# A change to a kernel

A Trainium2 kernel in raw Bass. Each change is traced through the code before it is run; then its result is given, and at the end why.

## The inputs

From the reference program:

~~~python
kernel_name = 'mk_recurrent_d1_jaxref_r8_0afde5'
~~~

The reference program's inputs, by name, type and shape:

~~~text
L0_attn_x: float32 [32, 256, 128]
L0_attn_ln1_w: float32 [128]
L0_attn_ln1_b: float32 [128]
L0_attn_ln2_w: float32 [128]
L0_attn_ln2_b: float32 [128]
L0_attn_time_decay: float32 [128]
L0_attn_time_first: float32 [128]
L0_attn_tmk: float32 [128]
L0_attn_tmv: float32 [128]
L0_attn_tmr: float32 [128]
L0_attn_att_kw: float32 [128, 128]
L0_attn_att_vw: float32 [128, 128]
L0_attn_att_rw: float32 [128, 128]
L0_attn_att_ow: float32 [128, 128]
L0_attn_f_tmk: float32 [128]
L0_attn_f_tmr: float32 [128]
L0_attn_f_kw: float32 [512, 128]
L0_attn_f_rw: float32 [128, 128]
L0_attn_f_vw: float32 [128, 512]
L0_ffn_gate_w: float32 [8, 128]
L0_ffn_shared_gate: float32 [256, 128]
L0_ffn_shared_up: float32 [256, 128]
L0_ffn_shared_down: float32 [128, 256]
L0_ffn_r_gate: float32 [8, 256, 128]
L0_ffn_r_up: float32 [8, 256, 128]
L0_ffn_r_down: float32 [8, 128, 256]
~~~

## The kernel

This version passes the check below. Parts that the changes do not touch are left out, as marked.

~~~python
import concourse.bass as bass
from concourse import mybir
from contextlib import ExitStack
BATCH, SEQ, CH = 32, 256, 128
TOKENS = BATCH * SEQ
P = 128
CHUNK = 512
BPC = CHUNK // SEQ
TPC = CHUNK // P
CHUNKS = TOKENS // CHUNK
TILES = TOKENS // P
FFN = 512
FQ = FFN // P
# ... lines 14 to 52 stand in the diff
    first, places = 8 * E_STEP + E_PLACE, 8 * (CHUNKS - 1 - E_STEP) - E_PLACE
    for slot in slots[:2]:
        put(first, *slot)
    slots = slots[2:]
    for n, slot in enumerate(slots):
        put(first + n * places // len(slots), *slot)
    for c in range(7):
        put(8 * (CHUNKS - 1) + 1 + c, "Z", c)
    for c in range(7, 15):
        put(8 * CHUNKS + c - 7, "Z", c)
    put(8 * CHUNKS + 8, "Z", 15)
    put(8 * CHUNKS + 9, "Z", 16)
    return steps
PLAN = plan()
def program(nc, x, vecs, cst, att_w, f_kw, f_vw, gate_w, sh_up, sh_dn, ex_w, out):
    f32, i32 = mybir.dt.float32, mybir.dt.int32
    ALU, ACT, AX = mybir.AluOpType, mybir.ActivationFunctionType, mybir.AxisListType
    xs_dram = nc.dram_tensor("tokens_by_expert", [XTILES * P, XROW], f32, kind="Internal").ap()
    routed_dram = nc.dram_tensor("routed_out", [TOKENS, CH], f32, kind="Internal").ap()
    ctx = ExitStack()
    with ctx:
        def sb(name, width, dt=f32):
            return ctx.enter_context(nc.sbuf_tensor(name, [P, width], dt))
        def sem(name):
            return ctx.enter_context(nc.semaphore(name))
        def bank(name):
            return ctx.enter_context(nc.psum_tensor(name, [P, CHUNK], f32))
        XN = sb("xn", TILES * XROW)
        XT = sb("xt", TOKENS)
        VEC = sb("vectors", 12)
        CST = sb("consts", NCST)
        ATT = sb("att", 5 * CH)
        FKW = sb("fkw", FFN)
        FVW = sb("fvw", FQ * CH)
        GW = sb("gw", EXPERTS)
        SUP = sb("sup", 2 * EF)
        SDN = sb("sdn", EQ * CH)
        PAD = sb("pad_row", XROW)
        R2 = sb("r2", TILES)
# ... lines 92 to 98 stand in the diff
        NM, NB, SD = (sb(n, TILES) for n in ("nm", "nb", "sd"))
        MX, POSF, SC = sb("mx", TILES), sb("posf", TILES), sb("sc", TILES)
        RT = sb("rt", 8 * EXPERTS)
        Z1, D1 = sb("z1", CHUNK), sb("d1", CHUNK)
        H1 = sb("h1", BPC * (SEQ + 1))
        XK, XV, XR = sb("xk", CHUNK), sb("xv", CHUNK), sb("xr", CHUNK)
# ... lines 105 to 107 left out
        DN, TV = sb("den_num", 2 * CHUNK), sb("tanh_d_and_value", 2 * CHUNK)
        (DEN, NUM), (TT, N2) = ((t[:, 0:CHUNK], t[:, CHUNK:2 * CHUNK]) for t in (DN, TV))
        DD, LQ = sb("dd", CHUNK), sb("lq", CHUNK)
        TR, RW = sb("tr", CHUNK), sb("rw", CHUNK)
        X2, Z2 = sb("x2", CHUNK), sb("z2", CHUNK)
        BS2, MV2, SM2 = sb("x2_bs", TPC * 6), sb("x2_mv", TPC * 2), sb("x2_sm", 3 * TPC)
        H2 = sb("h2", BPC * (SEQ + 1))
        D2, XK2, XR2 = sb("d2", CHUNK), sb("xk2", CHUNK), sb("xr2", CHUNK)
        TF, UU = sb("tf", CHUNK), D2
        RK = sb("rk", 2 * CHUNK)
        KK = sb("kk", FQ * CHUNK)
        TG = [sb(f"tg{q}", CHUNK) for q in range(EQ)]
        HS = [sb(f"hs{u}", EQ * CHUNK) for u in range(2)]
        XS = [sb(f"xs{u}", XROW) for u in range(NXS)]
        EW = [sb(f"ew{u}", EXW) for u in range(NEW)]
        XHS = sb("xh", NXH * (P + CH))
        XH = [XHS[:, u * (P + CH):(u + 1) * (P + CH)] for u in range(NXH)]
        CAND, OH, CUM = (XHS[:, k * TILES * EXPERTS:(k + 1) * TILES * EXPERTS] for k in range(3))
        PX = [sb(f"px{u}", EF) for u in range(2)]
        HX = [sb(f"hx{u}", EF) for u in range(NHX)]
        SH = [EW[c][:, 0:CHUNK] for c in range(HELD)]
        RR = [EW[u][:, 0:CHUNK] for u in range(4)]
        BK, BV = bank("bank_k"), bank("bank_v")
        FA, FB = bank("bank_fa"), bank("bank_fb")
        BO = bank("bank_out")
        RING = [bank(f"bank_ring{u}") for u in range(3)]
        GU, BX = RING[0:2], RING[2]
        s_w = sem("vectors_constants_router_loaded")
        s_wa = sem("attention_and_shared_weights_loaded")
        s_fill = sem("xs_dram_filled")
        s_pad = sem("pad_row_made")
        s_init = sem("constants_made")
# ... lines 140 to 146 stand in the diff
        s_r2 = sem("r2")
        s_w0, s_w1 = sem("decay_exp"), sem("decay_negated")
        s_lg, s_rt, s_oh, s_rm = sem("logits"), sem("routing_chain"), sem("routing_side_chain"), sem("routing_prefix")
        s_sc = sem("scores_made")
        s_sct = [sem(f"rows_of_chunk{c}_scattered") for c in range(CHUNKS)]
        s_held = sem("held_results_moved")
        s_z1, s_z1t, s_h1, s_d1, s_mix = sem("z1"), sem("z1_transposed"), sem("h1"), sem("d1"), sem("mixed")
# ... lines 154 to 156 left out
        s_ev, s_aa, s_bb, s_n2 = sem("ev"), sem("aa"), sem("bb"), sem("n2")
# ... lines 158 to 165 left out
        s_kv, s_u, s_s = sem("kv"), sem("u"), sem("s")
        s_sg, s_tg, s_su, s_hs = sem("sh_gate"), sem("sh_silu"), sem("sh_up"), sem("sh_h")
        s_sd, s_sh = sem("sh_down"), sem("sh_out")
        s_xs = [sem(f"xs_loaded{u}") for u in range(NXS)]
        s_ew = [sem(f"expert_weights_loaded{u}") for u in range(NEW)]
        s_xsc, s_bx, s_xh = sem("xs_scaled"), sem("x_transposed_and_down"), sem("xh_copied")
        s_gu, s_px, s_hx, s_dn = sem("gate_up"), sem("x_gated"), sem("x_h"), sem("x_down")
        s_yo = [sem(f"y_scattered{u}") for u in range(NXH)]
# ... lines 174 to 181 left out
        def tiles(ap):
            return ap.rearrange("p (j c) -> p j c", j=TPC)
# ... lines 184 to 191 left out
        def part(t, c, w):
            return t[:, c * w:(c + 1) * w]
        rows_of_xn = XN[:, :].rearrange("p (n c) -> p n c", c=XROW)
        def xn(c):
            return rows_of_xn[:, c * TPC:(c + 1) * TPC, 0:CH]
        def xn_tile(t):
# ... lines 198 to 211 stand in the diff
        def sent(n):
            return sum(1 for m in range(2, n) if m % NXH == n % NXH)
        def ring(k):
            return RING[k % 3]
        def transposed(eng, t):
            if t < 4:
                eng.wait_ge(s_bx, t + 1)
            else:
                eng.wait_ge(s_dn, t - 3)
        block = ctx.enter_context(nc.Block())
        def settle(eng):
            eng.sem_inc(s_settled, 1)
# ... lines 224 to 232 stand in the diff
            sp.dma_start(xs_dram.rearrange("(n p) c -> p n c", p=P),
                         PAD[:, :].unsqueeze(1).to_broadcast([P, XTILES, XROW])).then_inc(s_fill, 16)
            sp.dma_start(out[0:ADDED * CHUNK, :], x[0:ADDED * CHUNK, :]).then_inc(s_pre, 16)
            def load_rows(n):
                if n >= NXS:
                    m = n - NXS + 2
                    sp.wait_ge(s_yo[m % NXH], 16 * (sent(m) + 1))
                sp.dma_start(XS[n % NXS][:, :], xs_dram[n * P:(n + 1) * P, :]).then_inc(s_xs[n % NXS], 16)
            def load_weights(n):
                if n >= NEW:
                    sp.wait_ge(s_dn, n - NEW + 1)
                e = nc.sync.value_load(ET[0:1, n:n + 1], min_val=0, max_val=EXPERTS - 1)
                sp.dma_start(EW[n % NEW][:, :], ex_w[bass.ds(e * P, P), :]).then_inc(s_ew[n % NEW], 16)
            sp.wait_ge(s_rt, RT_DONE)
            sp.wait_ge(s_held, HELD)
            for n in range(NEW):
                load_weights(n)
            for c in range(CHUNKS):
                sp.wait_ge(s_sct[c], 16 * TPC)
            for n in range(NEW + AHEAD):
                load_rows(n)
            for n in range(NEW, XTILES):
                load_weights(n)
                if n + AHEAD < XTILES:
                    load_rows(n + AHEAD)
            def load_final_routed(c):
                if c >= 4:
                    sp.wait_ge(s_fy, c - 3)
                sp.dma_start(tiles(RR[c % 4]), rows(routed_dram, c)).then_inc(s_fr_in[c % 4], 16)
            def store(c):
                sp.wait_ge(s_fo, c - ADDED + 1)
                sp.dma_start(rows(out, c), xn(c)).then_inc(s_last, 16)
            sp.wait_ge(s_xn, CHUNKS)
            for c in range(ADDED, CHUNKS):
                sp.dma_start(tiles(XI[c % 4][:, :]), rows(x, c)).then_inc(s_fx[c % 4], 16)
            for u in range(NXH):
                sp.wait_ge(s_yo[u], 16 * sum(1 for m in range(2, XTILES + 2) if m % NXH == u))
            for c in range(CHUNKS):
                load_final_routed(c)
            for c in range(ADDED, CHUNKS):
                store(c)
            for u in range(4):
                sp.wait_ge(s_out[u], 16 * (ADDED // 4))
            sp.wait_ge(s_last, 16 * (CHUNKS - ADDED))
        @block.tensor
# ... lines 278 to 308 stand in the diff
            def z1_transpose(c):
                pe.wait_ge(s_z1, c + 1)
                if c > 0:
                    pe.wait_ge(s_d, c)
                for j in range(TPC):
                    last = nc.tensor.transpose(part(BK, j, P), part(Z1, j, P), ident)
# ... lines 315 to 321 stand in the diff
                    pe.wait_ge(s_n2, c)
                nc.tensor.matmul(BV[:, :], part(ATT, 1, CH), XV[:, :], start=True, stop=True).then_inc(s_v, 1)
            def receptance(c):
                pe.wait_ge(s_mix, 3 * c + 3)
                if c > 1:
# ... lines 327 to 341 stand in the diff
            def z2_transpose(c):
                pe.wait_ge(s_z2, TPC * c + TPC)
                for j in range(TPC):
                    last = nc.tensor.transpose(part(FB, j, P), part(Z2, j, P), ident)
                last.then_inc(s_z2t, 1)
            def ffn_receptance(c):
                pe.wait_ge(s_mix2, 2 * c + 1)
                for j in range(TPC):
                    last = nc.tensor.matmul(part(FB, j, CH), part(XR2, j, P), part(ATT, 4, CH), start=True, stop=True)
                last.then_inc(s_fr, 1)
            def ffn_key(c, q):
                if q == 0:
                    pe.wait_ge(s_mix2, 2 * c + 2)
                    pe.wait_ge(s_tr, min(c + 2, CHUNKS))
                elif q == 1:
                    pe.wait_ge(s_tf, c + 1)
                else:
                    pe.wait_ge(s_rk, 4 * c + q - 1)
                nc.tensor.matmul((FA, FB)[q % 2][:, :], part(FKW, q, P), XK2[:, :], start=True, stop=True)\
                  .then_inc(s_fk, 1)
# ... lines 362 to 370 stand in the diff
                    for j in range(TPC):
                        last = nc.tensor.matmul(part(BO, j, CH), KK[:, q * CHUNK + j * P:q * CHUNK + (j + 1) * P],
                                                part(FVW, q, CH), start=(q + j == 0), stop=(q + j == FQ + TPC - 2))
                last.then_inc(s_kv, 1)
            def shared_down(m):
                pe.wait_ge(s_hs, 2 * m + 2)
                b, h = ring(5 * (m + 1) + 2), HS[m % 2]
                for j in range(TPC):
                    for q in range(EQ):
                        last = nc.tensor.matmul(part(b, j, CH), h[:, q * CHUNK + j * P:q * CHUNK + (j + 1) * P],
                                                part(SDN, q, CH), start=(q == 0), stop=(q == EQ - 1))
                last.then_inc(s_sd, 1)
            def shared_part(m, q):
                if q == 0:
                    if m > 1:
                        pe.wait_ge(s_sh, m - 1)
                    pe.wait_ge(s_xt, m + 1)
                else:
                    pe.wait_ge(s_tg, 2 * m + 1)
                nc.tensor.matmul(ring(5 * m + 3 * q)[:, :], part(SUP, q, P), part(XT, m, CHUNK), start=True, stop=True)\
                  .then_inc(s_sg, 1)
                if q == 1:
                    pe.wait_ge(s_hs, 2 * m + 1)
                elif m > 0:
                    pe.wait_ge(s_tg, 2 * m)
                nc.tensor.matmul(ring(5 * m + 3 * q + 1)[:, :], part(SUP, EQ + q, P), part(XT, m, CHUNK),
                                 start=True, stop=True).then_inc(s_su, 1)
                if q == 0 and m > 0:
                    shared_down(m - 1)
            def expert_slot(n):
                if n == -2:
                    pe.wait_ge(s_hs, 2 * EARLY)
                    pe.wait_ge(s_sh, EARLY)
                    pe.wait_ge(s_rt, RT_PLACED)
                if 0 <= n < XTILES:
                    pe.wait_ge(s_xh, n + 1)
                    pe.wait_ge(s_ew[n % NEW], 16 * (n // NEW + 1))
                    if n >= 2:
                        pe.wait_ge(s_hx, n - 1)
                    w, xt = EW[n % NEW], XH[(n - 2) % NXH]
                    for q in range(2 * EQ):
                        last = nc.tensor.matmul(part(GU[n % 2], q, P), part(w, q, P), xt[:, 0:P],
                                                start=True, stop=True)
                    last.then_inc(s_gu, 1)
                if n > -2:
                    pe.wait_ge(s_xh, n + 2)
                if n + 2 < XTILES:
                    pe.wait_ge(s_xsc, n + 3)
                    last = nc.tensor.transpose(BX[:, 0:P], XS[(n + 2) % NXS][:, 0:CH], ident)
                    if n < 2:
                        last.then_inc(s_bx, 1)
                if n >= 2:
                    pe.wait_ge(s_hx, n - 1)
                    w, h = EW[(n - 2) % NEW], HX[(n - 2) % NHX]
                    for q in range(EQ):
                        last = nc.tensor.matmul(BX[:, P:P + CH], part(h, q, P), part(w, 2 * EQ + q, CH),
                                                start=(q == 0), stop=(q == EQ - 1))
                    last.then_inc(s_dn, 1)
            def final_sum(c):
                if c < CHUNKS:
# ... lines 431 to 434 left out
                    elif c == 0:
                        pe.wait_ge(s_hx, XTILES)
                        pe.wait_ge(s_xh, XTILES + 4)
                    nc.tensor.matmul(b[:, :], ident, RR[c % 4], start=True, stop=False)
                    nc.tensor.matmul(b[:, :], ident, part(XT, c, CHUNK), start=False, stop=True).then_inc(s_fy, 1)
            def fill(i, k):
                for kind, n, q in [(item + (0,))[:3] for item in PLAN[i][k]]:
                    if kind == "B":
# ... lines 443 to 449 stand in the diff
                    elif kind == "D":
                        shared_down(n)
                    elif kind == "E":
                        expert_slot(n)
                    elif kind == "Z":
                        final_sum(n)
            def step(i):
                C, P1 = 0 < i <= CHUNKS, i + 1 < CHUNKS
                if C:
# ... lines 459 to 461 left out
                fill(i, 0)
                fill(i, 1)
                fill(i, 2)
                fill(i, 3)
                fill(i, 4)
                if C:
                    z2_transpose(i - 1)
                fill(i, 5)
                fill(i, 6)
                if C:
                    ffn_receptance(i - 1)
                fill(i, 7)
                if C:
                    ffn_key(i - 1, 0)
                    ffn_key(i - 1, 1)
                if P1:
                    key_value(i + 1)
                if C:
                    ffn_key(i - 1, 2)
                    ffn_key(i - 1, 3)
                if P1:
                    receptance(i + 1)
                if C:
                    ffn_value(i - 1)
            pe.wait_ge(s_w, 16 * 3)
            first_transpose(0)
            z1_transpose(0)
            logits(0)
            pe.wait_ge(s_wa, 16 * 5)
# ... lines 491 to 506 stand in the diff
        def _(act):
            for dst, src, s in ((VEC[:, 0:NVEC], vecs, s_w), (CST[:, :], cst, s_w), (GW[:, :], gate_w, s_w),
                                (ATT[:, :], att_w, s_wa), (SUP[:, :], sh_up, s_wa), (SDN[:, :], sh_dn, s_wa),
                                (FKW[:, :], f_kw, s_wa), (FVW[:, :], f_vw, s_wa)):
                act.dma_start(dst, src).then_inc(s, 16)
            def first_xn(c):
# ... lines 513 to 519 stand in the diff
                act.wait_ge(s_xnt, c + 1)
                nc.scalar.activation(part(XT, c, CHUNK), first_bank(c)[:, :], ACT.Copy).then_inc(s_xt, 1)
            def scores():
                act.wait_ge(s_rt, RT_CHOSEN - 3)
                act.wait_ge(s_tok, 1)
# ... lines 525 to 529 left out
            def move_held(c):
                act.wait_ge(s_s, c + 1)
                act.wait_ge(s_sct[c], 16 * TPC)
                nc.scalar.activation(xn(c), tiles(SH[c]), ACT.Copy).then_inc(s_held, 1)
            def make_h1(c):
# ... lines 535 to 537 left out
                nc.scalar.activation(now(H1), batches(BK[:, :]), ACT.Identity, bias=vec(V_B1), scale=vec(V_G1))\
                  .then_inc(s_h1, 1)
# ... lines 540 to 549 left out
            def receptance(c):
                act.wait_ge(s_r, c + 1)
                if c > 0:
                    act.wait_ge(s_tn, c)
                nc.scalar.activation(TR[:, :], FA[:, :], ACT.Tanh, scale=0.5).then_inc(s_tr, 1)
# ... lines 555 to 561 left out
            def make_z2(c):
# ... lines 563 to 565 left out
                for j in range(TPC):
                    nc.scalar.activation(part(Z2, j, P), part(X2, j, P), ACT.Identity,
                                         bias=SM2[:, 2 * TPC + j:2 * TPC + j + 1],
                                         scale=SM2[:, TPC + j:TPC + j + 1]).then_inc(s_z2, 1)
            def make_h2(c):
# ... lines 571 to 573 left out
                nc.scalar.activation(now(H2), batches(FB[:, :]), ACT.Identity, bias=vec(V_B2), scale=vec(V_G2))\
                  .then_inc(s_h2, 1)
            def ffn_tanh(c):
                act.wait_ge(s_fr, c + 1)
                if c > 0:
                    act.wait_ge(s_u, c)
                nc.scalar.activation(TF[:, :], FB[:, :], ACT.Tanh, scale=0.5).then_inc(s_tf, 1)
            def ffn_relu(c, q):
# ... lines 582 to 584 left out
                nc.scalar.activation(part(RK, q % 2, CHUNK), (FA, FB)[q % 2][:, :], ACT.Relu).then_inc(s_rk, 1)
            def ffn_square(c, q):
# ... lines 587 to 589 left out
                nc.scalar.activation(part(KK, q, CHUNK), part(RK, q % 2, CHUNK), ACT.Square).then_inc(s_kk, 1)
            def shared_out(m):
                act.wait_ge(s_sd, m + 1)
                nc.scalar.activation(part(XT, m, CHUNK), ring(5 * (m + 1) + 2)[:, :], ACT.Copy).then_inc(s_sh, 1)
            def shared_part(m, q):
                act.wait_ge(s_sg, 2 * m + q + 1)
                if m > 0:
                    act.wait_ge(s_hs, 2 * m + q - 1)
                nc.scalar.activation(TG[q][:, :], ring(5 * m + 3 * q)[:, :], ACT.Silu).then_inc(s_tg, 1)
                if q == 0 and m > 0:
                    shared_out(m - 1)
            def scale_rows(n):
                act.wait_ge(s_xs[n % NXS], 16 * (n // NXS + 1))
                xs = XS[n % NXS]
                nc.scalar.activation(xs[:, 0:CH], xs[:, 0:CH], ACT.Identity, scale=xs[:, CH + 1:CH + 2])\
                  .then_inc(s_xsc, 1)
            def expert_slot(n):
# ... lines 607 to 614 left out
                if n >= 2 + NXH:
                    act.wait_ge(s_yo[n % NXH], 16 * sent(n))
                nc.scalar.activation(XH[n % NXH][:, a:b], BX[:, a:b], ACT.Copy).then_inc(s_xh, 1)
# ... lines 618 to 622 left out
            def final_part(c):
                if c < CHUNKS:
                    act.wait_ge(s_fy, c + 1)
                    nc.scalar.activation(part(XT, c, CHUNK), RING[c % 3][:, :], ACT.Silu).then_inc(s_fw, 1)
            def fill(i, k):
                for kind, n, q in [(item + (0,))[:3] for item in PLAN[i][k]]:
                    if kind == "B":
                        first_xn(n)
                    elif kind == "C":
                        first_xt(n)
                    elif kind == "S":
                        shared_part(n, q)
                    elif kind == "D":
                        shared_out(n)
                    elif kind == "E":
                        expert_slot(n)
                    elif kind == "Z":
                        final_part(n)
            def step(i):
                C, T, P1 = 0 < i <= CHUNKS, i < CHUNKS, i + 1 < CHUNKS
                fill(i, 0)
# ... lines 644 to 647 left out
                fill(i, 1)
                if C:
                    make_z2(i - 1)
                fill(i, 2)
                fill(i, 3)
                if T:
                    receptance(i)
                fill(i, 4)
                if C:
                    make_h2(i - 1)
                fill(i, 5)
                fill(i, 6)
                if C:
                    ffn_tanh(i - 1)
                fill(i, 7)
                if T:
                    nc.scalar.preload_act_table_set("natural_log_exp_and_others")
                if C:
# ... lines 666 to 668 left out
                if T:
                    inverse_of_den(i)
                if C:
                    ffn_relu(i - 1, 2)
                    ffn_relu(i - 1, 3)
# ... lines 674 to 684 stand in the diff
            act.wait_ge(s_w, 16 * 3)
            nc.scalar.activation(vec(V_W), vec(V_DECAY), ACT.Exp).then_inc(s_w0, 1)
            nc.scalar.preload_act_table_set("silu_and_others")
            first_xn(0)
            first_xt(0)
            act.wait_ge(s_init, 3)
            make_h1(0)
# ... lines 692 to 709 stand in the diff
        def _(pool):
            nc.gpsimd.memset(PAD[:, :], 0.0).then_inc(s_pad, 1)
            pool.wait_ge(s_pad, 1)
            nc.gpsimd.memset(PAD[:, CH:CH + 1].bitcast(i32), NOWHERE).then_inc(s_pad, 1)
            nc.gpsimd.memset(NH[:, :], -0.5).then_inc(s_init, 1)
            nc.gpsimd.memset(PP[:, :], NEG).then_inc(s_init, 1)
            for t in (H1, H2, E1, E2, EV, BA):
                last = nc.gpsimd.memset(t[:, :], 0.0)
            last.then_inc(s_init, 1)
# ... lines 719 to 743 left out
            def make_d1(c):
                pool.wait_ge(s_h1, c + 1)
                if c > 0:
                    pool.wait_ge(s_mix, 3 * c)
                nc.gpsimd.tensor_tensor(batches(D1[:, :]), now(H1), before(H1), ALU.subtract).then_inc(s_d1, 1)
# ... lines 749 to 773 left out
            def expert_slot(n):
                if n >= 2:
                    pool.wait_ge(s_xh, n + 3)
                    settle(pool)
                    nc.gpsimd.indirect_dma_start(
                        routed_dram, bass.IndirectOffsetOnAxis(ap=XS[(n - 2) % NXS][:, CH:CH + 1].bitcast(i32), axis=0),
                        XH[n % NXH][:, P:P + CH], None,
                        bounds_check=TOKENS - 1, oob_is_err=False).then_inc(s_yo[n % NXH], 16)
            def final_store(c):
                if 0 < c <= ADDED:
# ... lines 784 to 787 left out
                    nc.gpsimd.dma_start(rows(out, c - 1), xn(c - 1), accum_op=ALU.add).then_inc(s_out[(c - 1) % 4], 16)
            def fill(i, k):
                for kind, n, q in [(item + (0,))[:3] for item in PLAN[i][k]]:
                    if kind == "A":
                        first(n)
                    elif kind == "E":
                        expert_slot(n)
                    elif kind == "Z":
                        final_store(n)
            sending = iter(range(TILES))
            def scatter(count):
                for _, t in zip(range(count), sending):
                    scatter_rows(t)
            def step(i):
                C, T, P1 = 0 < i <= CHUNKS, i < CHUNKS, i + 1 < CHUNKS
                if C:
                    rstd_of_x2(i - 1)
                if P1:
# ... lines 806 to 839 stand in the diff
                    nc.vector.bn_aggr(part(MV, c * TPC + j, 2), part(BS[c % 2], j, 6)).then_inc(s_mv, 1)
            done = [0]
            def link(ins):
                done[0] += 1
                ins.then_inc(s_rt, 1)
                dve.wait_ge(s_rt, done[0])
            E, J = EXPERTS, TILES
            oh = OH[:, :].rearrange("p (e j) -> p e j", e=E)
            cum = CUM[:, :].rearrange("p (e j) -> p e j", e=E)
            rt = [part(RT, k, E) for k in range(8)]
# ... lines 850 to 860 stand in the diff
                                             ALU.mult))
                link(nc.vector.tensor_reduce(POSF[:, a:b], cand, AX.X, ALU.max))
# ... lines 863 to 869 stand in the diff
                link(nc.vector.tensor_copy(tot, cum[:, :, J - 1]))
            def routing_starts():
                dve.wait_ge(s_rm, 1)
                link(nc.vector.tensor_copy(before_me, BO[:, 0:E]))
                link(nc.vector.tensor_copy(counts, BO[:, E:2 * E]))
                link(nc.vector.tensor_tensor(cmp, counts.unsqueeze(2).to_broadcast([P, E, J]),
                                             CST[:, K_CAP:K_CAP + J].unsqueeze(1).to_broadcast([P, E, J]), ALU.is_gt))
                link(nc.vector.tensor_reduce(tiles_of, cmp, AX.X, ALU.add))
                link(nc.vector.tensor_tensor_scan(upto, CST[:, K_ONE:K_ONE + E], tiles_of, 0.0, ALU.mult, ALU.add))
# ... lines 879 to 881 left out
            def routing_rows():
                link(nc.vector.tensor_tensor(cum, cum, base.unsqueeze(2).to_broadcast([P, E, J]), ALU.add))
                link(nc.vector.tensor_tensor(cum, cum, oh, ALU.mult))
                link(nc.vector.tensor_reduce(POSF[:, :], CUM[:, :].rearrange("p (e j) -> p j e", e=E), AX.X, ALU.add))
                link(nc.vector.tensor_copy(POS[:, :], POSF[:, :]))
                X = 72
                last = CAND[0:1, 0:X * (E - 1)].rearrange("p (n e) -> p n e", e=E - 1)
# ... lines 889 to 902 stand in the diff
            def make_z1(c):
                dve.wait_ge(s_r2, c + 1)
                dve.wait_ge(s_xn, c + 1)
                if c > 0:
                    dve.wait_ge(s_z1t, c)
                nc.vector.tensor_tensor(tiles(Z1[:, :]), xn(c), per_tile(part(R2, c, TPC)), ALU.mult)\
# ... lines 909 to 916 left out
            def running_max(c):
                dve.wait_ge(s_k, c + 1)
                for b in range(BPC):
                    o = b * (SEQ + 1) + 1
                    nc.vector.tensor_tensor_scan(PP[:, o:o + SEQ], vec(V_W).to_broadcast([P, SEQ]),
                                                 part(BK, b, SEQ), NEG, ALU.add, ALU.max).then_inc(s_pp, 1)
            def differences(c):
# ... lines 924 to 926 left out
                nc.vector.tensor_tensor(now(E2), batches(BK[:, :]), now(PP), ALU.subtract).then_inc(s_b, 1)
# ... lines 928 to 931 left out
                nc.vector.scalar_tensor_tensor(batches(DD[:, :]), before(PP), vec(V_FIRST), batches(BK[:, :]),
                                               ALU.subtract, ALU.subtract).then_inc(s_d, 1)
            def wkv_b(c):
                dve.wait_ge(s_e2, c + 1)
                dve.wait_ge(s_v, c + 1)
                nc.vector.tensor_tensor(now(EV), now(E2), batches(BV[:, :]), ALU.mult).then_inc(s_ev, 1)
                dve.wait_ge(s_e1, c + 1)
                nc.vector.tensor_tensor_scan(BB, E1[:, :], E2[:, :], 0.0, ALU.mult, ALU.add).then_inc(s_bb, 1)
            def wkv_a(c):
# ... lines 941 to 943 left out
                nc.vector.scalar_tensor_tensor(N2, TT, 1.0, BV[:, :], ALU.subtract, ALU.mult).then_inc(s_n2, 1)
            def den_and_num(c):
# ... lines 946 to 954 left out
                dve.wait_ge(s_n2, c + 1)
# ... lines 956 to 961 left out
            def make_x2(c):
# ... lines 963 to 966 left out
                nc.vector.tensor_tensor(tiles(X2[:, :]), tiles(FB[:, :]), xn(c), ALU.add).then_inc(s_x2, 1)
                dve.wait_ge(s_x2, c + 1)
                for j in range(TPC):
                    nc.vector.bn_stats(part(BS2, j, 6), part(X2, j, P)).then_inc(s_bn2, 1)
# ... lines 971 to 984 left out
            def ffn_square(c, q):
# ... lines 986 to 988 left out
                rk = part(RK, 1, CHUNK)
                nc.vector.tensor_tensor(part(KK, q, CHUNK), rk, rk, ALU.mult).then_inc(s_kd, 1)
            def make_s(c):
                dve.wait_ge(s_kv, c + 1)
                dve.wait_ge(s_tf, c + 1)
                nc.vector.scalar_tensor_tensor(UU[:, :], TF[:, :], 1.0, BO[:, :], ALU.add, ALU.mult).then_inc(s_u, 1)
                dve.wait_ge(s_u, c + 1)
                if c >= HELD:
                    dve.wait_ge(s_sct[c], 16 * TPC)
                dst = xn(c) if c >= HELD else tiles(SH[c])
                nc.vector.scalar_tensor_tensor(dst, tiles(UU[:, :]), 0.5, tiles(X2[:, :]), ALU.mult, ALU.add)\
                  .then_inc(s_s, 1)
            def shared_part(m, q):
                dve.wait_ge(s_tg, 2 * m + q + 1)
                dve.wait_ge(s_su, 2 * m + q + 1)
                if q == 0 and m > 1:
                    dve.wait_ge(s_sd, m - 1)
                nc.vector.tensor_tensor(part(HS[m % 2], q, CHUNK), TG[q][:, :], ring(5 * m + 3 * q + 1)[:, :], ALU.mult)\
                  .then_inc(s_hs, 1)
            def expert_slot(n):
                if 0 <= n < XTILES:
                    dve.wait_ge(s_px, n + 1)
                    if n >= NHX:
                        dve.wait_ge(s_dn, n - NHX + 1)
                    nc.vector.tensor_tensor(HX[n % NHX][:, :], PX[n % 2][:, :], GU[n % 2][:, EF:2 * EF], ALU.mult)\
                      .then_inc(s_hx, 1)
            def final_part(c):
                if c > 0:
                    dve.wait_ge(s_fw, c)
                    dve.wait_ge(s_s, c)
                    if c == 1:
                        dve.wait_ge(s_held, HELD)
                    nc.vector.tensor_tensor(xn(c - 1), tiles(part(XT, c - 1, CHUNK)), xn(c - 1), ALU.mult)\
                      .then_inc(s_fv, 1)
                if c > ADDED:
# ... lines 1024 to 1026 left out
                    nc.vector.tensor_tensor(xn(c - 1), xn(c - 1), tiles(XI[u][:, :]), ALU.add).then_inc(s_fo, 1)
            def fill(i, k):
                for kind, n, q in [(item + (0,))[:3] for item in PLAN[i][k]]:
                    if kind == "A":
                        first_stats(n)
                    elif kind == "R":
                        routing(n)
                    elif kind == "S":
                        shared_part(n, q)
                    elif kind == "E":
                        expert_slot(n)
                    elif kind == "Z":
                        final_part(n)
            def step(i):
                C, T, P1 = 0 < i <= CHUNKS, i < CHUNKS, i + 1 < CHUNKS
                if C:
                    make_x2(i - 1)
                fill(i, 0)
                if T:
                    wkv_b(i)
                fill(i, 1)
                if T:
                    wkv_a(i)
                fill(i, 2)
                if T:
                    den_and_num(i)
                fill(i, 3)
                if P1:
                    time_mixes(i + 1)
                fill(i, 4)
                if C:
                    channel_mixes(i - 1)
                fill(i, 5)
                if T:
                    make_tn(i)
                fill(i, 6)
                if i + 2 < CHUNKS:
                    make_z1(i + 2)
                fill(i, 7)
                if C:
# ... lines 1067 to 1069 left out
                if C:
# ... lines 1071 to 1073 left out
                if C:
                    make_s(i - 1)
            first_stats(0)
            dve.wait_ge(s_w, 16 * 3)
            dve.wait_ge(s_w0, 1)
            nc.vector.tensor_scalar(vec(V_W), vec(V_W), -1.0, None, ALU.mult).then_inc(s_w1, 1)
            dve.wait_ge(s_w1, 1)
            dve.wait_ge(s_init, 3)
# ... lines 1082 to 1096 stand in the diff
    import numpy as np
    c = np.zeros((P, NCST), np.float32)
    p = np.arange(P)
    c[:, K_ID:K_ID + P] = np.eye(P)
    c[:, K_TRI:K_TRI + P] = p[:, None] < p[None, :]
    c[:, K_ONE:K_ONE + P] = 1.0
    c[:, K_E8:K_E8 + EXPERTS] = EXPERTS - np.arange(EXPERTS)
# ... lines 1104 to 1107 left out
def kernel(**inputs):
# ... lines 1109 to 1115 left out
    arrays = {
# ... lines 1117 to 1125 left out
        "ex_w": np.concatenate([
            a["ffn_r_gate"].transpose(0, 2, 1), a["ffn_r_up"].transpose(0, 2, 1),
            a["ffn_r_down"].transpose(0, 2, 1).reshape(EXPERTS, EQ, P, CH).transpose(0, 2, 1, 3)
            .reshape(EXPERTS, P, EQ * CH)], 2).reshape(EXPERTS * P, EXW),
# ... lines 1130 to 1132 left out
    args = {k: nc.dram_tensor(k, v.shape, mybir.dt.from_np(v.dtype), kind="ExternalInput").ap()
            for k, v in arrays.items()}
    args["out"] = nc.dram_tensor("out", (TOKENS, CH), mybir.dt.float32, kind="ExternalOutput").ap()
# ... lines 1136 to 1138 left out
~~~

## The check

Each version is built for the chip and then run in the instruction-level simulator with its race detector on. The run must end, and the outputs must be finite and agree with the reference within bounds. A version can fail by a data race, a semaphore race, a deadlock, NaN or inf, wrong values, a read of memory that it has not written, or a refusal by the build. The simulator fills memory that was never written with NaN and refuses most reads of bytes that still belong to an earlier tile.

## Change 1, to the kernel above

~~~diff
--- before.py
+++ after.py
@@ -14,39 +14,45 @@
 EXPERTS = 8
 EF = 256
 EQ = EF // P
-GROUP = 4
-GT = GROUP * TPC
 XTILES = TILES + EXPERTS - 1
 XROW = CH + 4
 EXW = 2 * EF + EQ * CH
 NOWHERE = 1 << 20
 EPS = 1e-5
 NEG = -1e38
-NXS, NEW, NXH, NHX, AHEAD = 12, 5, 8, 3, 4
+NXI, NXS, NEW, NXH, NHX, AHEAD = 6, 12, 5, 8, 3, 4
 (V_G1, V_B1, V_G2, V_B2, V_DECAY, V_FIRST, V_TMK, V_TMV, V_TMR, V_FTMK, V_FTMR, V_W) = range(12)
 NVEC = 11
 K_ID, K_TRI, K_ONE, K_E8, K_CAP, K_TILE, K_TOK = 0, 128, 256, 384, 392, 456, 536
 NCST = K_TOK + TILES
-FIRST = 4
+SETS = ((0, 2), (2, 5), (5, 9), (9, 13), (13, 16))
 EARLY = 16
-E_STEP, E_PLACE = 7, 0
-HELD = 3
+E_STEP, E_PLACE = 7, 4
+HELD = 4
 ADDED = 12
 def plan():
     steps = [[[] for _ in range(8)] for _ in range(CHUNKS + 2)]
     def put(place, *item):
         steps[place // 8][place % 8].append(item)
-    for c in range(FIRST, CHUNKS):
-        step, k = 8 * (c // 4 - 1), c % 4
-        for kind, place in (("A", k // 2), ("B", 2 + k), ("C", 3 + k)):
-            put(step + place, kind, c)
-    for part, place in enumerate((1, 7, 15, 23, 25, 27, 29)):
-        put(place, "R", part)
+    for s, (a, b) in enumerate(SETS):
+        step = 8 * (s - 1)
+        for k, c in enumerate(range(a, b) if s > 0 else ()):
+            if c >= 4:
+                put(step + k // 2, "A", c)
+            put(step + 3 + k, "B", c)
+            if k > 0:
+                put(step + 3 + k, "C", c - 1)
+        if s > 0:
+            put(step + 3 + b - a, "C", b - 1)
+        put(step + 7 if s > 0 else 1, "R", s)
+    for part, place in enumerate((32, 33, 35)):
+        put(place, "R", len(SETS) + part)
     shared = [("S", m, q) for m in range(CHUNKS) for q in range(2)] + [("D", CHUNKS - 1)]
-    del shared[:4]
+    del shared[:2]
     for i in range(E_STEP):
-        for k in ((1, 4, 7) if i < 3 else (0, 2, 4, 5, 6)):
-            put(8 * i + k, *shared.pop(0))
+        for k in ((0, 1, 2) if i < 4 else (0, 1, 2, 4, 5, 6)):
+            if shared:
+                put(8 * i + k, *shared.pop(0))
     for k, item in enumerate(shared):
         put(8 * E_STEP + k, *item)
     slots = [("E", n) for n in range(-2, XTILES + 2)]
@@ -92,7 +98,7 @@
         POS = sb("pos", TILES, i32)
         ET = sb("expert_of_tile", 80, i32)
         NH = sb("minus_half", TILES)
-        XI = [sb(f"xi{u}", CHUNK) for u in range(4)]
+        XI = [sb(f"xi{u}", CHUNK) for u in range(NXI)]
         BS = [sb(f"bs{u}", TPC * 6) for u in range(2)]
         MV = sb("mv", TILES * 2)
         VE, RS = sb("ve", 2 * TILES), sb("rs", 2 * TILES)
@@ -140,7 +146,7 @@
         s_tok = sem("token_numbers_written")
         s_half = sem("output_weights_halved")
         s_settled = sem("settled")
-        s_xi = [sem(f"x_loaded{u}") for u in range(4)]
+        s_xi = [sem(f"x_loaded{u}") for u in range(NXI)]
         s_bn, s_mv, s_nm, s_ve = sem("x_partial_stats"), sem("x_stats"), sem("x_minus_mean"), sem("x_var_eps")
         s_rs, s_nb, s_ve2, s_std = sem("x_rstd"), sem("x_minus_mean_rstd"), sem("xn_var_eps"), sem("x_std")
         s_xn, s_xnt, s_xt = sem("xn_made"), sem("xn_transposed"), sem("xt_made")
@@ -198,14 +204,17 @@
             return XN[:, t * XROW:t * XROW + CH]
         def halves(t, c):
             return t[:, 2 * c * TPC:(2 * c + 1) * TPC], t[:, (2 * c + 1) * TPC:2 * (c + 1) * TPC]
+        def set_of(c):
+            return [s for s, (a, b) in enumerate(SETS) if a <= c < b][0]
         def first_bank(c):
-            return (BV, FA, FB, FB)[c] if c < FIRST else (BK, BV)[c % 2]
+            s = set_of(c)
+            return (BV, FB)[c] if s == 0 else (BK, BV)[(c - SETS[s][0]) % 2]
         def stats(t, a, b):
             v = t[:, 2 * a:2 * b].rearrange("p (j s) -> p s j", s=2)
             return v[:, 0, :], v[:, 1, :]
         def rows(dram, c):
             return dram[c * CHUNK:(c + 1) * CHUNK, :].rearrange("(j p) c -> p j c", p=P)
-        RT_CHOSEN = 4 * (CHUNKS // GROUP)
+        RT_CHOSEN = 4 * len(SETS)
         RT_COUNTED = RT_CHOSEN + EXPERTS + 1
         RT_PLACED = RT_COUNTED + 12
         RT_DONE = RT_PLACED + 2
@@ -224,9 +233,9 @@
         @block.sync
         def _(sp):
             def load_x(c):
-                if c >= 4:
-                    sp.wait_ge(s_xn, c - 3)
-                sp.dma_start(tiles(XI[c % 4][:, :]), rows(x, c)).then_inc(s_xi[c % 4], 16)
+                if c >= NXI:
+                    sp.wait_ge(s_xn, c - NXI + 1)
+                sp.dma_start(tiles(XI[c % NXI][:, :]), rows(x, c)).then_inc(s_xi[c % NXI], 16)
             for c in range(CHUNKS):
                 load_x(c)
             sp.wait_ge(s_pad, 2)
@@ -278,31 +287,33 @@
         def _(pe):
             def first_transpose(c):
                 pe.wait_ge(s_xn, c + 1)
-                if c == FIRST - 1:
-                    pe.wait_ge(s_xt, c)
-                elif c >= FIRST and c % 4 == 0:
-                    pe.wait_ge(s_h1, c // 4 + 1)
-                elif c >= FIRST and c % 4 == 1:
-                    pe.wait_ge(s_n2, c // 4)
-                elif c >= FIRST:
+                s = set_of(c)
+                k = c - SETS[s][0]
+                if s > 0 and k == 0:
+                    pe.wait_ge(s_h1, s + 1)
+                elif s > 0 and k == 1:
+                    pe.wait_ge(s_n2, s)
+                elif s > 0:
                     pe.wait_ge(s_xt, c - 1)
                 for j in range(TPC):
                     last = nc.tensor.transpose(part(first_bank(c), j, P), xn_tile(c * TPC + j), ident)
                 last.then_inc(s_xnt, 1)
             def logits(c):
                 pe.wait_ge(s_xt, c + 1)
-                if c >= FIRST and c % 4 == 0:
-                    pe.wait_ge(s_rt, c - 2)
-                    if c > 8:
-                        pe.wait_ge(s_u, c // 4 - 2)
+                s = set_of(c)
+                a = SETS[s][0]
+                if s > 0 and c == a:
+                    pe.wait_ge(s_rt, 4 * (s - 1) + 2)
+                    if s > 2:
+                        pe.wait_ge(s_u, s - 2)
                 for j in range(TPC):
                     t = c * TPC + j
-                    last = nc.tensor.matmul(part(BO, t % GT, EXPERTS), part(XT, t, P), GW[:, :],
+                    last = nc.tensor.matmul(part(BO, t - a * TPC, EXPERTS), part(XT, t, P), GW[:, :],
                                             start=True, stop=True)
                 last.then_inc(s_lg, 1)
             def routing_prefix():
                 pe.wait_ge(s_rt, RT_COUNTED)
-                pe.wait_ge(s_u, 2)
+                pe.wait_ge(s_u, 3)
                 nc.tensor.matmul(BO[:, 0:EXPERTS], CST[:, K_TRI:K_TRI + P], RT[:, 0:EXPERTS], start=True, stop=True)
                 nc.tensor.matmul(BO[:, EXPERTS:2 * EXPERTS], CST[:, K_ONE:K_ONE + P], RT[:, 0:EXPERTS],
                                  start=True, stop=True).then_inc(s_rm, 1)
@@ -315,7 +326,7 @@
                 last.then_inc(s_z1t, 1)
             def key_value(c):
                 pe.wait_ge(s_mix, 3 * c + 1)
-                pe.wait_ge(s_xt, min(4 * c + 4, CHUNKS) if c > 0 else 1)
+                pe.wait_ge(s_xt, SETS[c][1] if 0 < c < len(SETS) else CHUNKS if c > 0 else 1)
                 nc.tensor.matmul(BK[:, :], part(ATT, 0, CH), XK[:, :], start=True, stop=True).then_inc(s_k, 1)
                 pe.wait_ge(s_mix, 3 * c + 2)
                 if c > 0:
@@ -327,15 +338,13 @@
                     pe.wait_ge(s_rk, 4 * c - 5)
                 elif c > 0:
                     pe.wait_ge(s_tr, c)
-                else:
-                    pe.wait_ge(s_xt, 2)
                 nc.tensor.matmul(FA[:, :], part(ATT, 2, CH), XR[:, :], start=True, stop=True).then_inc(s_r, 1)
             def attention_out(c):
                 pe.wait_ge(s_rw, c + 1)
                 if c > 0:
                     pe.wait_ge(s_rk, 4 * c)
                 else:
-                    pe.wait_ge(s_xt, FIRST)
+                    pe.wait_ge(s_xt, 2)
                 for j in range(TPC):
                     last = nc.tensor.matmul(part(FB, j, CH), part(RW, j, P), part(ATT, 3, CH), start=True, stop=True)
                 last.then_inc(s_att, 1)
@@ -362,9 +371,9 @@
             def ffn_value(c):
                 if c > 0:
                     pe.wait_ge(s_u, c)
-                if c < 2:
+                if c + 2 < len(SETS):
                     pe.wait_ge(s_rt, 4 * c + 10)
-                elif c == 2:
+                elif c + 2 == len(SETS):
                     pe.wait_ge(s_rt, RT_COUNTED + 2)
                 for q in range(FQ):
                     pe.wait_ge((s_kk, s_kd)[q % 2], 2 * c + 1 + q // 2)
@@ -443,7 +452,7 @@
                         first_transpose(n)
                     elif kind == "C":
                         logits(n)
-                    elif kind == "R" and n == 5:
+                    elif kind == "R" and n == len(SETS) + 1:
                         routing_prefix()
                     elif kind == "S":
                         shared_part(n, q)
@@ -491,16 +500,10 @@
             pe.wait_ge(s_half, 1)
             shared_part(0, 0)
             first_transpose(1)
+            key_value(0)
+            logits(1)
+            receptance(0)
             shared_part(0, 1)
-            logits(1)
-            first_transpose(2)
-            shared_part(1, 0)
-            key_value(0)
-            logits(2)
-            first_transpose(3)
-            receptance(0)
-            shared_part(1, 1)
-            logits(3)
             for i in range(CHUNKS + 2):
                 step(i)
         @block.scalar
@@ -513,7 +516,7 @@
                 act.wait_ge(s_nb, c + 1)
                 for j in range(TPC):
                     t = c * TPC + j
-                    last = nc.scalar.activation(xn_tile(t), part(XI[c % 4], j, P), ACT.Identity,
+                    last = nc.scalar.activation(xn_tile(t), part(XI[c % NXI], j, P), ACT.Identity,
                                                 bias=NB[:, t:t + 1], scale=part(RS, 2 * c * TPC + j, 1))
                 last.then_inc(s_xn, 1)
             def first_xt(c):
@@ -674,11 +677,11 @@
                     ffn_square(i - 1, 2)
                 if P1:
                     decays(i + 1)
-                if i == 2:
+                if i == 3:
                     scores()
                 if T:
                     nc.scalar.preload_act_table_set("silu_and_others")
-                if i == 5:
+                if i == 6:
                     for c in range(HELD):
                         move_held(c)
             nc.scalar.preload_act_table_set("natural_log_exp_and_others")
@@ -692,18 +695,12 @@
             first_xn(1)
             act.wait_ge(s_wa, 16 * 5)
             nc.scalar.activation(part(ATT, 3, CH), part(ATT, 3, CH), ACT.Copy, scale=0.5).then_inc(s_half, 1)
+            shared_part(0, 0)
             first_xt(1)
-            first_xn(2)
-            shared_part(0, 0)
-            shared_part(0, 1)
-            first_xt(2)
-            first_xn(3)
-            shared_part(1, 0)
-            first_xt(3)
-            shared_part(1, 1)
             nc.scalar.preload_act_table_set("natural_log_exp_and_others")
             decays(0)
             nc.scalar.preload_act_table_set("silu_and_others")
+            shared_part(0, 1)
             for i in range(CHUNKS + 2):
                 step(i)
         @block.gpsimd
@@ -806,34 +803,33 @@
                     make_d1(i + 1)
                 for k in range(4):
                     fill(i, k)
-                if 3 < i < E_STEP:
-                    scatter(20)
-                for k in range(4, 8):
-                    fill(i, k)
-                if i == 3:
+                if i == 4:
                     pool.wait_ge(s_fill, 16)
                     pool.wait_ge(s_rt, RT_PLACED)
                     pool.wait_ge(s_sc, 3)
                     pool.wait_ge(s_tok, 1)
-                    scatter(6)
+                if 4 <= i <= E_STEP:
+                    scatter((10, 22, 22, 10)[i - 4])
+                for k in range(4, 8):
+                    fill(i, k)
                 if T:
                     make_rw(i)
             first(0)
             token_numbers()
             first(1)
+            make_d1(0)
             first(2)
-            make_d1(0)
             first(3)
             for i in range(CHUNKS + 2):
                 step(i)
         @block.vector
         def _(dve):
             def first_stats(c):
-                dve.wait_ge(s_xi[c % 4], 16 * (c // 4 + 1))
+                dve.wait_ge(s_xi[c % NXI], 16 * (c // NXI + 1))
                 if c > 1:
                     dve.wait_ge(s_mv, TPC * (c - 1))
                 for j in range(TPC):
-                    nc.vector.bn_stats(part(BS[c % 2], j, 6), part(XI[c % 4], j, P)).then_inc(s_bn, 1)
+                    nc.vector.bn_stats(part(BS[c % 2], j, 6), part(XI[c % NXI], j, P)).then_inc(s_bn, 1)
                 dve.wait_ge(s_bn, TPC * c + TPC)
                 settle(dve)
                 for j in range(TPC):
@@ -850,11 +846,12 @@
             tot, before_me, counts, tiles_of, upto, base = rt[0], rt[1], rt[2], rt[3], rt[4], rt[5]
             cmp = CAND[:, :].rearrange("p (e k) -> p e k", e=E)
             def routing_choice(g):
-                a, b = g * GT, (g + 1) * GT
-                lg = part(BO, 0, GT * E).rearrange("p (j e) -> p j e", e=E)
-                cand = part(CAND, g, GT * E).rearrange("p (j e) -> p j e", e=E)
+                a, b = (n * TPC for n in SETS[g])
+                GT = b - a
+                lg = BO[:, 0:(b - a) * E].rearrange("p (j e) -> p j e", e=E)
+                cand = CAND[:, a * E:b * E].rearrange("p (j e) -> p j e", e=E)
                 oh_je = OH[:, :].rearrange("p (e j) -> p j e", e=E)[:, a:b, :]
-                dve.wait_ge(s_lg, GROUP * (g + 1))
+                dve.wait_ge(s_lg, SETS[g][1])
                 link(nc.vector.tensor_reduce(MX[:, a:b], lg, AX.X, ALU.max))
                 link(nc.vector.tensor_tensor(cand, lg, MX[:, a:b].unsqueeze(2).to_broadcast([P, GT, E]), ALU.is_equal))
                 link(nc.vector.tensor_tensor(cand, cand, CST[:, K_E8:K_E8 + E].unsqueeze(1).to_broadcast([P, GT, E]),
@@ -863,7 +860,7 @@
                 nc.vector.tensor_tensor(oh_je, cand, POSF[:, a:b].unsqueeze(2).to_broadcast([P, GT, E]), ALU.is_equal)\
                   .then_inc(s_oh, 1)
             def routing_counts():
-                dve.wait_ge(s_oh, CHUNKS // GROUP)
+                dve.wait_ge(s_oh, len(SETS))
                 for e in range(E):
                     link(nc.vector.tensor_tensor_scan(cum[:, e, :], CST[:, K_ONE:K_ONE + J], oh[:, e, :], 0.0,
                                                       ALU.mult, ALU.add))
@@ -889,14 +886,14 @@
                 link(nc.vector.tensor_tensor(last, CST[0:1, K_TILE:K_TILE + X].unsqueeze(2).to_broadcast([1, X, E - 1]),
                                              upto[0:1, 0:E - 1].unsqueeze(1).to_broadcast([1, X, E - 1]), ALU.is_ge))
                 nc.vector.tensor_reduce(CUM[0:1, 0:X], last, AX.X, ALU.add).then_inc(s_oh, 1)
-                dve.wait_ge(s_oh, CHUNKS // GROUP + 1)
+                dve.wait_ge(s_oh, len(SETS) + 1)
                 link(nc.vector.tensor_copy(ET[0:1, 0:X], CUM[0:1, 0:X]))
             def routing(n):
-                if n < CHUNKS // GROUP:
+                if n < len(SETS):
                     routing_choice(n)
-                elif n == 4:
+                elif n == len(SETS):
                     routing_counts()
-                elif n == 5:
+                elif n == len(SETS) + 1:
                     routing_starts()
                 else:
                     routing_rows()
@@ -1082,15 +1079,13 @@
             first_stats(1)
             make_z1(0)
             first_stats(2)
-            first_stats(3)
             time_mixes(0)
             shared_part(0, 0)
-            shared_part(0, 1)
+            first_stats(3)
             make_z1(1)
             running_max(0)
             differences(0)
-            shared_part(1, 0)
-            shared_part(1, 1)
+            shared_part(0, 1)
             for i in range(CHUNKS + 2):
                 step(i)
 def constants():
~~~

### Trace

1. The hunks, in order.
- Constants: GROUP, GT and FIRST go. NXI=6 and SETS=((0,2),(2,5),(5,9),(9,13),(13,16)) arrive, HELD goes 3 to 4, E_PLACE 0 to 4.
- `plan()`: placement of A, B, C, R and S items.
- XI and `s_xi`: 4 to 6 buffers.
- `first_bank`, `set_of`, `RT_CHOSEN` (16 to 20).
- SP `load_x`: modulus NXI.
- PE: waits of `first_transpose`, `logits`, `routing_prefix`, `key_value`, `receptance`, `attention_out`, `ffn_value`; the prologue.
- ACT: XI index, steps of `scores` and `move_held`, the prologue.
- Pool: scatter counts and position; the prologue.
- DVE: XI index, routing groups, the prologue.

2. Constants. CHUNKS=16, TPC=4, TILES=64, XTILES=71. HELD=4 makes SH use EW[0..3]; NEW=5, so the buffers exist. `sp.wait_ge(s_held, HELD)` precedes `load_weights(0)`. XI grows by 2 x 2 KiB per partition. The full SBUF total cannot be formed, since lines 105 to 107 are left out; growth is 4096 bytes plus nothing else.

3. Does the final phase agree with XI? `load_final` uses `XI[c % 4]` and `s_fx[c % 4]` for c=12..15 after `s_xn>=16`: buffers 0..3. The DVE read `XI[u]` stands in left-out lines 1024 to 1026, unchanged; `u` is presumably the same modulus. `s_xn>=16` means ACT has read all XI. The DVE's `bn_stats` reads of XI precede through `s_nb`. This closes.

4. `load_x`, first reuse: c=6 waits `s_xn>=1`, so XI[0] has been read by `first_xn(0)`. c=15 waits s_xn>=10, chunk 9, slot 3, and 15%6=3. DVE waits 16*(15//6+1)=48 on s_xi[3], loads 3, 9, 15: three. Only one load per slot is in flight, since the reuse wait implies the earlier load was consumed. Pool's `first(c)` does not print its operands; it works on statistics. The waits in `load_x` hold SP's own queue; DVE waits for its loads on `s_xi`.

5. Plan. Set 1 (2,5), step=0: c=2: B at 3; c=3: B at 4, C2 at 4; c=4: A at 1 (k=2), B at 5, C3 at 5; C4 at 6; R1 at 7. R0 at 1. Set 2 (5,9), step 8: A5,A6 at 8, A7,A8 at 9; B5..8 at 11..14; C5..7 at 12..14, C8 at 15; R2 at 15. Set 3 step 16 and set 4 step 24 (13,14 at 24, 15 at 25; B 27..29; C15 at 30; R4 at 31). R5, R6, R7 at 32, 33, 35. Order within place 4: B3 then C2, by the loop (B, then C of c-1). Each C(c) uses XT written by the C item on ACT, which follows B there.

6. In PE, B3 precedes C2 at place 4. B3 is `first_transpose(3)`: k=1, waits `s_n2>=1`. B4: k=2, waits `s_xt>=3`, chunk 2's XT done, bank BK free. ACT at place 4: B3 is `first_xn(3)`, then C2 `first_xt(2)` waits s_xnt>=3, transpose from place 3. Place 5: PE B4 waits s_xt 3 from ACT place 4. No cycle. Set 2, four members: c=7 waits s_xt>=6, which is chunk 5, same bank BK; c=8 waits s_xt>=7, chunk 6, bank BV. Correct.

7. Bank BK at set s k=0: wait `s_h1>=s+1`. Step i=s-1 transposes z1 of chunk s into BK, read by ACT `make_h1(s)`. Set 1 in step 0: z1_transpose(1) occurs in the hidden lines 459 to 461 (P1, i+1=1) and make_h1(1) early in ACT's step 0 (lines 644 to 647). Previously c=4, c//4=1, waited s_h1>=2; now s=1 waits 2. Identical. BV: s_n2>=s means `wkv_a(s-1)` read BV; that runs in DVE step s-1 before place 2. B at place 4. Good.

8. `key_value(c)` for c>0 overwrites BK and BV; it waits s_xt >= SETS[c][1]: c=1 gives 5, the end of set 1. In step i=c-1 set c is transposed, so all of its XT copies must finish: count is right. c=4 gives 16; c>=5 gives 16. ACT's C4 at place 6 precedes the end. Key_value(0) waits s_xt>=1 and writes BK and BV. BV read by `first_xt(0)`: first_bank(0)=BV, closed by s_xt>=1.

9. BK at key_value(0): z1_transpose(0) in BK, read by make_h1(0); s_mix follows h1, closes. Set 0 uses BV and FB: chunk 1 in FB. `attention_out(0)` writes FB after `s_xt>=2`. Closes. `receptance(0)` writes FA, which nobody used earlier now; no wait needed.

10. Ring: shared_part(0,0) writes ring 0 and 1; shared_part(0,1) ring 3=0 and 4=1, waiting `s_tg>=1` and `s_hs>=1`. `del shared[:2]` removes m=0 only, which the prologue now runs. Remaining: 30 S plus D = 31. Steps 0..3 give 12, steps 4..6 give 18: 30, so the last D goes to place 8*7+0=56. E starts at first=60. First E slots: `first=8*7+4=60`, after D at 56. Places = 8*8-4=60, last slot 60+59=119 at most, below 8*15+1=121 for Z. Closes.

11. Order of DVE and ACT around shared parts. PE prologue: key_value(0), logits(1), receptance(0), shared_part(0,1), which waits s_tg>=1 then s_hs>=1. DVE: time_mixes(0), shared_part(0,0) (hs 1), first_stats(3), make_z1(1), running_max(0), differences(0), shared_part(0,1). ACT: shared_part(0,0), first_xt(1), decays(0), shared_part(0,1). `time_mixes(0)` needs Pool d1(0), which needs s_h1>=1 and nothing from ACT later.

12. Does make_z1(1) hang? It needs s_r2>=2, s_xn>=2 and s_z1t>=1: ACT's first_xn(1) precedes. r2 is made by a hidden line, formerly also before first(3) on Pool? Pool runs first(1), make_d1(0), first(2), first(3). DVE's first_stats(2) precedes time_mixes(0), so Pool's first(2) after make_d1 is fed. first_stats(3) follows shared_part(0,0), not dependent on Pool's later work. first_stats(2) needs `s_mv>=4`, its own.

13. ACT decays(0) needs s_pp and differences from DVE, which precede DVE's shared_part(0,1); no dependence on TG[1]. ACT's `shared_part(0,1)` then makes TG[1]; DVE waits s_tg>=2. PE emits s_su after s_hs>=1. No cycle. In old order decays(0) came last; ACT now does step 0 after shared_part(0,1), fine. DVE's running_max(0) needs s_k>=1 from key_value(0), which precedes shared_part(0,1) on PE.

14. Step 0 shared items at places 0,1,2: S(1,0), S(1,1), S(2,0). PE S(1,0) waits s_xt>=2, s_tg>=2, then shared_down(0) waits s_hs>=2. S(2,0) waits `s_sh>=1` and `s_xt>=3` at place 2. XT of chunk 2 comes from C2 at place 4: PE, with B2 at place 3, has not yet issued the transpose of chunk 2. Is S(2,0) truly at place 2 of step 0?

15. `for k in ((0, 1, 2) if i < 4 ...)` with `put(8*i + k, *shared.pop(0))`: shared after deletion is S(1,0), S(1,1), S(2,0). So yes, place 2. PE code: `if m > 1: wait s_sh >= m-1`; `pe.wait_ge(s_xt, m + 1)` is s_xt>=3. `first_transpose(2)` sits on PE at place 3, later in the same queue, and s_xt is incremented only by ACT `first_xt`, whose third call waits `s_xnt>=3`. The prologue performs only first_xt(0) and first_xt(1).

16. Recheck that no other route raises s_xt to 3.ACT's `s_xt` increment is the printed line in `first_xt`, called only for items "C" and twice in the new prologue; PE's `first_transpose` is called only for "B" and twice in the prologue. `shared_out` also writes XT but increments `s_sh`. The removed prologue calls `first_xt(2)` and `first_transpose(2)` were what earlier fed S(2,0). XT of chunk 2 is not otherwise produced.

17. Other engines behind it: ACT at place 2 runs shared_part(2,0), waiting `s_sg>=5`, an increment that PE has not issued. DVE at its place 2 waits `s_tg>=5`. PE itself holds at s_xt>=3 with s_xt at 2, and its queue cannot reach place 3. The order is fixed in program text, so no schedule avoids it.

18. Remaining places, briefly. Logits widths: the largest set is 4 chunks, 16 tiles x 8 = 128 columns of BO, inside 512. `routing_choice` link count is 4 per set, giving RT_CHOSEN=20. `logits` at set s waits `4*(s-1)+2`, two links of set s-1, both BO readers (MX and is_equal). Scatter counts 10+22+22+10=64=TILES. `GT` is local in `routing_choice`, and no other printed use remains.

19. Weighing: XI, banks and routing counts close as far as printed lines show. The forced fault is in step 0, where S(2,0) at place 2 waits for a transpose placed at 3 on the same PE queue. The forecast is a hang before step 0 finishes.

Verdict before the run: it deadlocks (chance of passing: 3 in 100).

### Result

The version deadlocked.

~~~text
DeadlockException: Deadlock detected!
simulate(): machine quiescent with 40 timeline(s) still parked — deadlock:
  Core 0: ACT waits for PE, PE waits for ACT.
  Core 0: ACT is stuck at I-3982 (EventSemaphore, just before kernel.py:601): sh_gate (Sem198) is 4 and must be >= 5. PE I-1554 (Matmult, kernel.py:399) would add 1, but PE is stuck at it; 27 more instructions would add to it.
  Core 0: PE is stuck at I-1554 (Matmult, kernel.py:399): xt_ma
~~~

## Trying a fix

Steps 14 to 17 found this. PE's matmul behind `xt_ma`, where the message is cut, is S(2,0) holding on `s_xt`; ACT's `sh_gate` stands at 4, needing 5. Step 0's third item must follow C2; place 4 appends it after C2. Later steps already have their XT.

~~~diff
--- before.py
+++ after.py
@@ -51,5 +51,5 @@
     del shared[:2]
     for i in range(E_STEP):
-        for k in ((0, 1, 2) if i < 4 else (0, 1, 2, 4, 5, 6)):
+        for k in ((0, 1, 4) if i == 0 else (0, 1, 2) if i < 4 else (0, 1, 2, 4, 5, 6)):
             if shared:
                 put(8 * i + k, *shared.pop(0))
~~~

At place 4 each queue meets B3 and C2 before S(2,0), so the third `first_xt` precedes its wait. Step 0 still takes three items, leaving D alone at place 56. On DVE the item now follows `time_mixes(1)`, which needs `d1` from Pool but nothing behind S(2,0). The remaining risk is a second fault past step 0, in routing, scattering or left-out lines; the printed counts there agree, so a pass is likely. Chance of passing: 82 in 100.

The patched version passed the check.

The run confirms that placing S(2,0) after C2 ends the deadlock; the patched version was not run on a chip. The patch cures the cycle and gives up only that item's early place in step 0. "each queue meets B3 and C2" is false for DVE, whose `fill` skips both kinds, and for Pool, whose `fill` skips S as well; it holds for PE and ACT. The forecast's need of `time_mixes(1)` for `d1` rests on left-out lines.

## Why change 1 failed

The deciding rule comes from the code's waits and queue order: an item must not wait for work that, through queue order or the waits of other engines, can run only after the item itself. Work on another queue may be waited for as long as its chain of waits does not lead back behind the item. The Trainium skill on TensorE says only LDWEIGHTS is pulled ahead, matmuls stay in program order, and ScalarE is strict FIFO. A chip would hang too (not run). Before the change, the removed prologue calls for chunk 2 protected this wait.

The trace in hindsight. The forecast was right. Steps 14 to 17 decided it, and they hold.

Step 3 is false in "`load_final` uses `XI[c % 4]`": a plain `for c in range(ADDED, CHUNKS)` loop on SP issues those loads, while `load_final_routed` loads `RR`. It is also false that the read of `XI[u]` stands in left-out lines 1024 to 1026: the line with `tiles(XI[u][:, :])` is printed just after them. Its "`u` is presumably the same modulus" is a guess, since the line that sets `u` is not printed, and its ordering through `s_nb` rests on a left-out producer.

Step 7 rests on the left-out lines around `z1_transpose(1)`, step 12 on the unprinted maker of `s_r2`. The patched version keeps the banks, counts and XI indices that the trace closed, and it passed, so those doubts are settled for the simulator.

To carry over. When prologue work moves into a placed schedule, compare each item's semaphore wait with the place of its producer on every in-order queue involved: here the item needing chunk 2's `s_xt` stood at place 2 and its producers at 3 and 4.
